# A change to a kernel

A Trainium2 kernel in Tile. Each change is traced through the code before it is run; then its result is given, and at the end why.

## The reference

~~~python
import numpy as np
import jax
import jax.numpy as jnp
def _softmax(x, axis=-1):
    return jax.nn.softmax(x, axis=axis)
def _gelu(x):
    return jax.nn.gelu(x, approximate=True)
def _silu(x):
    return jax.nn.silu(x)
def _sigmoid(x):
    return jax.nn.sigmoid(x)
def _layernorm(x, axis=-1, eps=1e-5):
    m = jnp.mean(x, axis=axis, keepdims=True)
    v = jnp.var(x, axis=axis, keepdims=True)
    return (x - m) / jnp.sqrt(v + eps)
def _scatter_add(tgt, idx, src, axis=0):
    return tgt.at[idx].add(src)
def _segment_sum(src, seg, n):
    return jax.ops.segment_sum(src, seg, n)
kernel_name = 'mk_adj_resnorm_d1_adj_256_13a3ee'
def setup_inputs(seed: int = 0):
    np.random.seed(seed)
    _w = jnp.asarray
    def _rec_inputs():
        import jax
        import jax.numpy as jnp
        _gk = jax.random.key(seed)
        x = 7.22e-05 + 1 * jax.random.normal(jax.random.fold_in(_gk, 1), (8, 4096, 256), jnp.float32)
        _w = (1.0 + jnp.arange(4096, dtype=jnp.float32)) ** -0.5
        _w = _w / _w.mean()
        _pij = jnp.clip(0.00195312 * _w[:, None] * _w[None, :], 0.0, 1.0)
        _a = jax.random.uniform(jax.random.fold_in(_gk, 2), (4096, 4096)) < _pij
        _a = jnp.logical_or(_a, jnp.swapaxes(_a, -1, -2))
        _a = jnp.logical_or(_a, jnp.eye(4096, dtype=bool))
        _af = _a.astype(jnp.float32)
        _af = _af * jax.random.uniform(jax.random.fold_in(_gk, 3), (4096, 4096), jnp.float32, 0.05, 0.119748)
        adj = _af
        return x, adj
    x, adj = _rec_inputs()
    def _L0_gnn_setup():
        import jax, jax.numpy as jnp
        import numpy as np
        B, N, F_IN, F_OUT = (8, 4096, 256, 256)
        key = jax.random.key(seed)
        k1, k2, k3 = jax.random.split(key, 3)
        H = jax.random.normal(k1, (B, N, F_IN), dtype=jnp.float32)
        W = jax.random.normal(k2, (F_IN, F_OUT), dtype=jnp.float32) * (1.0 / np.sqrt(F_IN))
        A = jax.random.normal(k3, (N, N), dtype=jnp.float32) * (1.414 * np.sqrt(2.0 / (N + N)))
        return {'H': H, 'W': W, 'A': A}
    _L0_gnn_all = _L0_gnn_setup()
    _L0_gnn_in = {k: v for k, v in _L0_gnn_all.items() if k in ('W', )}
    del _L0_gnn_all
    return {
        "x": x,
        "adj": adj,
        "L0_gnn_W": _L0_gnn_in["W"],
    }
def reference(x, adj, L0_gnn_W):
    import jax
    import jax.numpy as jnp
    def _L0_gnn_ref(H, W, A):
        import jax, jax.numpy as jnp
        import numpy as np
        B, N, F_IN, F_OUT = (8, 4096, 256, 256)
        HW = jnp.einsum('bnf,fo->bno', H, W)
        A_norm = jax.nn.relu((A + A.T) * 0.5)
        D = jnp.sum(A_norm, axis=1)
        D_safe = jnp.where(D > 0, D, 1.0)
        d_inv_sqrt = jnp.where(D > 0, D_safe ** (-0.5), 0.0)
        DAD = d_inv_sqrt[:, None] * A_norm * d_inv_sqrt[None, :]
        L_norm = jnp.eye(N, dtype=H.dtype) - DAD
        out = jnp.einsum('nm,bmo->bno', L_norm, HW)
        return jax.nn.relu(out)
    x = _layernorm(x + _L0_gnn_ref(x, L0_gnn_W, adj), axis=-1)
    return x
~~~

## The kernel

This version passes the check below. Parts that the changes do not touch are left out, as marked.

~~~python
from contextlib import ExitStack, nullcontext
import numpy as np
import concourse.bass as bass
import concourse.tile as tile
from concourse import mybir
from concourse.masks import make_identity
from concourse._compat import with_exitstack
F32 = mybir.dt.float32
AF = mybir.ActivationFunctionType
ALU = mybir.AluOpType
AX = mybir.AxisListType
BF16 = mybir.dt.bfloat16
I32 = mybir.dt.int32
U32 = mybir.dt.uint32
U8 = mybir.dt.uint8
UNITS = [
    (
        [(6, 6), (4, 14), (4, 28), (4, 20), (2, 34), (2, 12), (0, 0), (2, 4)],
        [(66, 2, 42), (204, 2, 24), (131, 2, 38), (37, 2, 40), (14, 2, 26), (13, 2, 0), (107, 2, 18), (30, 2, 32), (151, 2, 2)],
        (2, 36),
        [
            [(-1, 0, 0, 4)],
# ... lines 23 to 353 left out
SEQ = [*range(1, 10), 0, *range(10, 16)]
HUBS = [2] * 16
# ... lines 356 to 363 left out
):
    nc = tc.nc
    B, N, F = x.shape
    FO = w.shape[1]
    P = 128
    S = 512
    A = S // P
    NS = N // S
    NB = N // P
    FC = F // P
    G = B * FO
    NU = NB // 2
    Q = 64
    E = 32
    QU = P // E
    NE = 2 * QU
    HOLD = 10
    RING = 12
    TAIL = 4
    EPS = 1e-5
    FIRST = NE + 7
    NM = max(FIRST, *(len(kinds) for _, kinds, *_ in UNITS))
    NC = G // S
    M1 = NB + 1
    L = P // 2
    T = 2
    BLOCKS = [[1, NB - 2], *([T * u, T * u + 1] for u in range(1, NU - 1)), [NB - 1]]
    ALONE = 3
    def blocks(u):
        return len(BLOCKS[u])
    def woven(w):
        return 0 < w < NB // T - 1
    def rows_of(ap, m, bs=slice(None)):
        if not woven(m // T):
            return ap[bs, m * P : (m + 1) * P, :].rearrange("b p f -> p b f")
        return pair_of(ap, m // T, bs)[:, :, m % T, :]
    def pair_of(ap, w, bs):
        return ap[bs, w * T * P : (w + 1) * T * P, :].rearrange("b (p t) f -> p b t f", t=T)
    def firsts(u):
        return min(len(UNITS[u][1]), FIRST - NE)
    def groups(mask):
        return [g for g in range(NE) if mask >> g & 1]
    def halves_of(u):
        singles, kinds, (n, first), *_ = UNITS[u]
        runs = [(1 << g, n, at) for g, (n, at) in enumerate(singles)] + kinds
        runs.append(((1 << QU * blocks(u)) - 1, n, first))
        at = {k + i: mask for mask, n, k in runs for i in range(n)}
        assert sorted(at) == list(range(len(at))) and len(at) == sum(n for _, n, _ in runs)
        return [(at[2 * t], at.get(2 * t + 1, 0)) for t in range((len(at) + 1) // 2)]
    halves = [halves_of(u) for u in range(NU)]
    tiles = [len(h) for h in halves]
    def owner(u, t):
        top, bottom = halves[u][t]
        if top & (top - 1) == 0 and bottom & (bottom - 1) == 0:
            return ALONE
        m = top | bottom
        return 2 if m & 15 and m >> QU else int(m >> QU > 0)
    tmax = max(tiles)
    const = ctx.enter_context(tc.tile_pool(name="const", bufs=1))
    dram = ctx.enter_context(tc.tile_pool(name="dram", bufs=1, space=bass.MemoryType.DRAM))
    ident = const.tile([P, P], F32, name="ident")
    make_identity(nc, ident)
    w_sb = const.tile([P, FC, FO], F32, name="w_sb")
    nc.scalar.dma_start(w_sb, w.rearrange("(c p) o -> p c o", p=P))
    uses = const.tile([P, NB, N // E], U8, name="uses")
    part = const.tile([P, NB, NS], F32, name="part")
    neg_half = const.tile([P, NB], F32, name="neg_half")
    nc.vector.memset(neg_half, -0.5)
    e = const.tile([P, NB], F32, name="e")
    r = const.tile([P, NB], F32, name="r")
    minus_r = const.tile([P, NB], F32, name="minus_r")
    a_dram = dram.tile([NS * N + 1, S], F32, name="a_dram")
    g_dram = dram.tile([N + 1, G], F32, name="g_dram")
    psum = ctx.enter_context(tc.tile_pool(name="psum", bufs=4, space=bass.MemoryType.PSUM))
    ipool = ctx.enter_context(tc.tile_pool(name="ipool", bufs=2))
    zero = ipool.tile([NB, P], F32, tag="wide_0", name="zero", bufs=1)
# ... lines 440 to 442 left out
    def region(i, j):
        return a_dram[(i * NS + j) * S : (i * NS + j + 1) * S, :].rearrange("(p a) s -> p a s", a=A)
    lower = const.tile([P, P], BF16, name="lower")
    ones = const.tile([P, P], BF16, name="ones")
# ... lines 447 to 450 left out
    iota_q = const.tile([P, P], BF16, name="iota_q")
# ... lines 452 to 454 left out
    iota_p = const.tile([P, 1], F32, name="iota_p")
# ... lines 456 to 458 left out
    jval = const.tile([P, NB], F32, name="jval")
# ... lines 460 to 462 left out
    carry = const.tile([P, NM, M1], BF16, name="carry")
    nc.vector.memset(carry, 1.0)
    nc.vector.memset(carry[:, :, 0:1], 0.0)
    NT = NE + NM
# ... lines 467 to 476 left out
    def start_of(u, g, size):
        m = BLOCKS[u][g // QU]
        return (m // A * S * S + m % A * P + g % QU * E * (size == E)) // size
# ... lines 480 to 499 left out
    tables = const.tile([P, ends[-1]], I32, name="tables")
# ... lines 501 to 509 left out
    own = const.tile([P, NE, 2], F32, name="own")
# ... lines 511 to 514 left out
    over = const.tile([P, NU], F32, name="over")
    kinds_in = [const.tile([P, NM, M1], BF16, name=f"kinds_in_{n}") for n in range(2)]
    ahead_of = [const.tile([P, NM, M1], BF16, name=f"ahead_of_{n}") for n in range(2)]
    for n in range(2):
        nc.vector.memset(kinds_in[n][:, :, 0:1], 0.0)
    plan = {}
    def wide(k, name):
        return ipool.tile([P, NM, NB], F32, tag=name, name=f"{name}_{k}", bufs=1)
    def match(n, u, pat, k, masks, by):
        full = [P, k, NB]
        f = wide(f"{u}_{n}", "wide_0")[:, :k]
        beside = wide(f"{u}_{n}", "wide_1")[:, :k].bitcast(I32)
        nc.vector.tensor_tensor(
            beside, pat.unsqueeze(1).to_broadcast(full), masks.unsqueeze(2).to_broadcast(full), ALU.bitwise_and
# ... lines 529 to 532 left out
        best = ipool.tile([P, NB], F32, tag="best", name=f"best_{u}_{n}", bufs=1)
        nc.vector.tensor_reduce(best, f.rearrange("p k m -> p m k"), AX.X, ALU.max)
        nc.vector.tensor_scalar(best, best, 0.5, None, ALU.max)
        nc.vector.tensor_tensor(
            kinds_in[n][:, :k, 1:], f, best.unsqueeze(1).to_broadcast(full), ALU.is_equal
# ... lines 538 to 547 left out
    def patterns(u):
        def t(shape, name, dtype=F32, **kw):
            return ipool.tile(shape, dtype, tag=name, name=f"{name}_{u}", **kw)
        def weave(out, pairs_of, by):
            nc.vector.scalar_tensor_tensor(out, pairs_of[:, :, 1], by, pairs_of[:, :, 0], ALU.mult, ALU.add)
        used = wide(f"used_{u}", "wide_0").rearrange("p k m -> p (k m)")[:, : NE * NB]
        used = used.rearrange("p (s m) -> p s m", m=NB)
        nb = blocks(u)
# ... lines 556 to 563 left out
        for n, b in spans:
            diag = used[:, :, BLOCKS[u][b] : BLOCKS[u][b] + n]
            nc.vector.tensor_tensor(diag, diag, own[:, :, b : b + n], ALU.max)
        if HUBS[u]:
            nc.vector.memset(used[:, :, : HUBS[u]], 0.0)
        halved = wide(f"two_{u}", "wide_1")
        two = halved[:, :QU]
        weave(two, used.rearrange("p (b h) m -> p b h m", h=2), 2.0)
# ... lines 572 to 580 left out
        match(0, u, code, k, beyond[:, u, :k], weight[:, NM - k :])
        plan[u] = pat, code
    def ranks(n, k, q):
        nc.tensor.matmul(
            q, lhsT=ones, rhs=ahead_of[n][:, :k], start=True, stop=False, skip_group_check=True
        )
        nc.tensor.matmul(
            q[:, :, :NB],
            lhsT=lower,
            rhs=kinds_in[n][:, :k, 1:],
            start=False,
            stop=True,
            skip_group_check=True,
        )
    def count(u, q):
        k = NE + firsts(u)
        ranks(0, k, q[:, : k * M1].rearrange("p (k m) -> p k m", m=M1))
    def place(u, q):
        pat, code = plan[u]
        n = firsts(u)
        k, kk = NE + n, len(UNITS[u][1])
        q = q[:, : k * M1].rearrange("p (k m) -> p k m", m=M1)
        full = [P, k, NB]
        fits, at = wide(f"fits_{u}", "wide_0")[:, :k], wide(f"at_{u}", "wide_1")[:, :k]
        nc.vector.tensor_tensor(
            fits, q[:, :, :NB], limit[:, u, :k].unsqueeze(2).to_broadcast(full), ALU.is_le
# ... lines 607 to 610 left out
        def small(name):
            return ipool.tile([P, NM], F32, tag=name, name=f"{name}_{u}", bufs=1)
        left, begin = small("left"), small("begin")
        if n:
            nc.vector.tensor_tensor(begin[:, :n], q[:, NE:, NB], limit[:, u, NE:k], ALU.min)
        yield
        nc.vector.tensor_tensor(fits, fits, kinds_in[0][:, :k, 1:], ALU.mult)
        nc.vector.tensor_tensor(at, at, fits, ALU.mult)
        slot = ipool.tile([P, NB], F32, tag="slot", name=f"slot_{u}", bufs=3)
        nc.vector.tensor_reduce(slot, at.rearrange("p k m -> p m k"), AX.X, ALU.add)
        if n:
            nc.vector.tensor_sub(left[:, :n], limit[:, u, NE:k], begin[:, :n])
            nc.vector.tensor_add(begin[:, :n], begin[:, :n], base[:, u, NE:k])
        if kk > n:
            nc.vector.tensor_copy(left[:, n:kk], limit[:, u, k : NE + kk])
            nc.vector.tensor_copy(begin[:, n:kk], base[:, u, k : NE + kk])
        by = ipool.tile([P, NM], F32, tag="by", name=f"by_{u}", bufs=1)
        if kk:
            nc.vector.scalar_tensor_tensor(by[:, :kk], left[:, :kk], 0.0, weight[:, NM - kk :], ALU.is_gt, ALU.mult)
        yield
        taken = ipool.tile([P, NB], F32, tag="none", name=f"taken_{u}", bufs=1)
        nc.vector.tensor_scalar(taken, slot, 0.0, 512.0, ALU.is_gt, ALU.mult)
        open_ = ipool.tile([P, NB], I32, tag="open", name=f"open_{u}", bufs=1)
        nc.vector.tensor_add(open_, taken, code)
        match(1, u, open_, kk, beyond[:, u, NE : NE + kk], by[:, :kk])
        plan[u] = pat, slot, left, begin
    def count_more(u, q):
        k = len(UNITS[u][1])
        ranks(1, k, q[:, : k * M1].rearrange("p (k m) -> p k m", m=M1))
    def place_more(u, q):
        pat, slot, left, begin = plan[u]
        k = len(UNITS[u][1])
        q = q[:, : k * M1].rearrange("p (k m) -> p k m", m=M1)[:, :, :NB]
        full = [P, k, NB]
        fits, at = wide(f"fits2_{u}", "wide_0")[:, :k], wide(f"at2_{u}", "wide_1")[:, :k]
        nc.vector.tensor_tensor(fits, q, left[:, :k].unsqueeze(2).to_broadcast(full), ALU.is_le)
        nc.vector.tensor_tensor(at, q, begin[:, :k].unsqueeze(2).to_broadcast(full), ALU.add)
        nc.vector.tensor_tensor(fits, fits, kinds_in[1][:, :k, 1:], ALU.mult)
        nc.vector.tensor_tensor(at, at, fits, ALU.mult)
        more = ipool.tile([P, NB], F32, tag="best", name=f"more_{u}", bufs=1)
        nc.vector.tensor_reduce(more, at.rearrange("p k m -> p m k"), AX.X, ALU.add)
        nc.vector.tensor_add(slot, slot, more)
        none = ipool.tile([P, NB], F32, tag="none", name=f"none2_{u}", bufs=1)
        nc.vector.tensor_scalar(none, slot, 0.0, None, ALU.is_equal)
        rest = ipool.tile([P, M1], BF16, tag="rest", name=f"rest_{u}", bufs=2)
        nc.vector.memset(rest[:, 0:1], 0.0)
        nc.vector.scalar_tensor_tensor(rest[:, 1:], pat, 0.0, none, ALU.is_gt, ALU.mult)
        before = ipool.tile([P, M1], BF16, tag="before", name=f"before_{u}", bufs=2)
        nc.vector.tensor_tensor_scan(before, carry[:, 0], rest, 0.0, ALU.mult, ALU.add)
        plan[u] = slot, rest, before
        yield
    def count_rest(u, q):
        _, rest, before = plan[u]
        nc.tensor.matmul(q, lhsT=ones, rhs=before, start=True, stop=False, skip_group_check=True)
        nc.tensor.matmul(
            q[:, :NB], lhsT=lower, rhs=rest[:, 1:], start=False, stop=True, skip_group_check=True
        )
    def place_rest(u, q):
        slot, rest, _ = plan[u]
        room, first = (n * L for n in UNITS[u][2])
        nc.vector.tensor_scalar(over[:, u : u + 1], q[:, NB : NB + 1], float(room), None, ALU.is_gt)
        fits = ipool.tile([P, NB], F32, tag="best", name=f"fits1_{u}", bufs=1)
        nc.vector.scalar_tensor_tensor(fits, q[:, :NB], float(room), rest[:, 1:], ALU.is_le, ALU.mult)
        pos = ipool.tile([P, NB], F32, tag="pos1", name=f"pos1_{u}", bufs=1)
        nc.vector.scalar_tensor_tensor(pos, q[:, :NB], float(first), fits, ALU.add, ALU.mult)
        yield
        nc.vector.tensor_add(slot, slot, pos)
        ip = ipool.tile([P, NB], I32, tag="open", name=f"ip_{u}", bufs=1)
        nc.vector.tensor_scalar(ip, slot, -1.0, None, ALU.add)
        digit = ipool.tile([P, NB], I32, tag="digit", name=f"digit_{u}", bufs=1)
        at = ipool.tile([P, 2, NB], F32, tag="at", name=f"at_{u}", bufs=3)
        nc.vector.tensor_single_scalar(digit, ip, 7, ALU.arith_shift_right)
        nc.vector.tensor_copy(at[:, 0], digit)
        nc.vector.tensor_single_scalar(digit, ip, P - 1, ALU.bitwise_and)
        nc.vector.tensor_copy(at[:, 1], digit)
        plan[u] = at
    def spread(u, hot, val):
        at, n = plan[u], tiles[u]
        plan[u] = hot, val
        for m in range(0, NB, NB // 4):
            ms = slice(m, m + NB // 4)
            nc.vector.tensor_tensor(
                hot[:, ms],
                iota_q.unsqueeze(1).to_broadcast([P, NB // 4, P]),
                at[:, 1, ms].unsqueeze(2).to_broadcast([P, NB // 4, P]),
                ALU.is_equal,
            )
            if m % (NB // 2):
                yield
        inn = val[:, :, 1, :n]
        nc.vector.tensor_tensor(
            inn,
            iota_q[:, :n].unsqueeze(1).to_broadcast([P, NB, n]),
            at[:, 0, :].unsqueeze(2).to_broadcast([P, NB, n]),
            ALU.is_equal,
        )
        yield
        nc.vector.tensor_tensor(
            val[:, :, 0, :n], inn, jval.unsqueeze(2).to_broadcast([P, NB, n]), ALU.mult
        )
        yield
        nc.vector.tensor_scalar(inn, inn, iota_p, None, ALU.mult)
    def collect(u, pl):
        hot, val = plan[u]
        for m in range(NB):
            nc.tensor.matmul(
                pl,
                lhsT=hot[:, m],
                rhs=val[:, m, :, : tiles[u]],
                start=(m == 0),
                stop=(m == NB - 1),
                skip_group_check=True,
            )
            yield
    def index(u, pl):
        t = tiles[u]
        def small(name, dtype=F32, bufs=1):
            return ipool.tile([P, tmax], dtype, tag=name, name=f"{name}_{u}", bufs=bufs)[:, :t]
        low, gi = small("low"), small("gi", U32, 3)
        nc.vector.tensor_scalar(low, pl[:, 1, :], float(N), None, ALU.add)
        nc.vector.scalar_tensor_tensor(gi, pl[:, 0, :], float(P), low, ALU.mult, ALU.add)
        four, at, ai = small("four", I32), small("row"), small("ai", U32, 3)
        nc.vector.tensor_copy(four, pl[:, 0, :])
        nc.vector.tensor_single_scalar(four, four, 2, ALU.arith_shift_right)
        nc.vector.tensor_copy(at, four)
        nc.vector.scalar_tensor_tensor(at, at, float(NS * S - A), pl[:, 0, :], ALU.mult, ALU.add)
        nc.vector.scalar_tensor_tensor(at, pl[:, 1, :], float(A), at, ALU.mult, ALU.add)
        ts = slice(tiles_at[u], tiles_at[u] + t)
        nc.vector.scalar_tensor_tensor(low, at, 0.0, offset_of[:, ts], ALU.is_lt, ALU.mult)
        nc.vector.tensor_scalar(at, at, float(NS * N), None, ALU.add)
        if u == 0:
            other = ipool.tile([P, t], U32, tag="other", name="other", bufs=1)
            step = start_of(0, QU, P) - start_of(0, 0, P)
            also = small("also")
            nc.vector.tensor_scalar(also, at, float(NS * N), float(step), ALU.is_lt, ALU.mult)
            nc.vector.tensor_tensor(also, also, low, ALU.add)
            nc.vector.scalar_tensor_tensor(other, at, float(S // P), also, ALU.mult, ALU.add)
        nc.vector.tensor_tensor(at, at, scale_of[:, ts], ALU.mult)
        nc.vector.tensor_tensor(ai, at, low, ALU.add)
        plan[u] = (gi, ai, other) if u == 0 else (gi, ai)
    def run(steps):
        for _ in steps:
            pass
    with (
        tc.tile_pool(name="adj", bufs=4) as blocks_pool,
        tc.tile_pool(name="sym", bufs=3) as spool,
        tc.tile_pool(name="xin", bufs=2) as xpool,
        tc.tile_pool(name="stat1", bufs=2) as stat1,
        ExitStack() as holds,
    ):
        hpool = {
            m: holds.enter_context(tc.tile_pool(name=f"hold_{m}", bufs=1)) for m in range(NB - HOLD, NB)
        }
        strips = holds.enter_context(tc.tile_pool(name="strips", bufs=10))
        def load_adj(i, j):
            t = blocks_pool.tile([P, A, S], F32, tag="adj", name=f"adj_{i}_{j}")
            for w in range(A // T):
                lo = i * S + w * T * P
                order = "(p t) s -> p t s" if woven(lo // (T * P)) else "(t p) s -> p t s"
                nc.sync.dma_start(
                    t[:, w * T : (w + 1) * T], adj[lo : lo + T * P, j * S : (j + 1) * S].rearrange(order, t=T)
                )
            return t
        def columns(j, a):
            lo = a // T * T * P
            return slice(lo + a % T, lo + T * P, T) if woven((j * A + a) // T) else slice(a * P, (a + 1) * P)
        def symmetrise(i, j, tij, tji, sym):
            for a in range(A):
                pt = psum.tile([P, S], F32, tag="b0", name=f"tr_{i}_{j}_{a}")
                for c in range(A):
                    ins = nc.tensor.transpose(pt[:, c * P : (c + 1) * P], tji[:, c, columns(i, a)], ident)
                done_pe.append(ins.ins)
                ways = [woven(j * A // T + w) for w in range(A // T)]
                runs = [(0, S, ways[0])] if ways[0] == ways[1] else [(w * T * P, (w + 1) * T * P, ways[w]) for w in range(2)]
                for lo, hi, way in runs:
                    new, old, out_ = pt[:, lo:hi], tij[:, a, lo:hi], sym[:, a, lo:hi]
                    if way:
                        old = old.rearrange("p (w k t) -> p w t k", t=T, k=P)
                        new, out_ = (v.rearrange("p (w t k) -> p w t k", t=T, k=P) for v in (new, out_))
                    nc.vector.tensor_add(out_, new, old)
                yield
        def keep(i, j, sym, diag):
            nc.scalar.activation(sym, sym, AF.Relu, scale=0.5)
            rows = slice(i * A, (i + 1) * A)
            sums = stat1.tile([P, A, S // E], F32, tag="sums", name=f"sums_{i}_{j}", bufs=3)
            nc.vector.tensor_reduce(sums, sym.rearrange("p a (c q) -> p a c q", q=E), AX.X, ALU.add)
            ins = nc.gpsimd.tensor_scalar(
                uses[:, rows, j * S // E : (j + 1) * S // E], sums, 0.0, None, ALU.is_gt
            )
            flags.append(ins.ins)
            nc.vector.tensor_reduce(part[:, rows, j], sums, AX.X, ALU.add)
            nc.scalar.dma_start(region(i, j), sym)
            if i == j:
                for a in range(A):
                    nc.gpsimd.tensor_copy(diag[:, a, :], sym[:, a, a * P : (a + 1) * P])
        def degrees(i):
            ms = slice(i * A, (i + 1) * A)
            deg = stat1.tile([P, A], F32, tag="deg", name=f"deg_{i}")
            none = stat1.tile([P, A], F32, tag="none", name=f"none_{i}")
            nc.vector.tensor_reduce(deg, part[:, ms, :], AX.X, ALU.add)
            nc.vector.tensor_scalar(none, deg, 0.0, None, ALU.is_le)
            nc.vector.tensor_add(e[:, ms], deg, none)
            nc.gpsimd.tensor_tensor(r[:, ms], e[:, ms], neg_half[:, :A], ALU.pow)
            nc.vector.tensor_scalar(minus_r[:, ms], r[:, ms], -1.0, None, ALU.mult)
        def lower_diagonal(i, diag):
            ms = slice(i * A, (i + 1) * A)
            minus_e = stat1.tile([P, A], F32, tag="minus_e", name=f"minus_e_{i}")
            nc.vector.tensor_scalar(minus_e, e[:, ms], -1.0, None, ALU.mult)
            for a in range(A):
                nc.vector.scalar_tensor_tensor(
                    diag[:, a, :], ident, minus_e[:, a : a + 1], diag[:, a, :], ALU.mult, ALU.add
                )
                nc.gpsimd.dma_start(region(i, i)[:, a, a * P : (a + 1) * P], diag[:, a, :])
        held = {}
        lead = [psum.tile([P, S], F32, tag="b1", name=f"lead_{c}") for c in range(G // S)]
        done = []
        done_pe = []
        waiting = []
        loads = []
        def load(t, source):
            with tc.issue_after(loads[-1]) if loads else nullcontext():
                loads.append(nc.gpsimd.dma_start(t, source).ins)
        def fetch(m):
            t = strips.tile([P, P], F32, tag="strip", name=f"strip_{m}")
            load(t, region(m // A, 0)[:, m % A, :P])
            return t
        def multiply(m, g, strip):
            for c in range(G // S):
                nc.tensor.matmul(
                    lead[c],
                    lhsT=strip,
                    rhs=g[:, c * S : (c + 1) * S],
                    start=not done,
                    stop=len(done) == NB - 1,
                    skip_group_check=True,
                )
                yield
            done.append(m)
        def form(m, known, alone=False):
            H = B // 2
            xin = []
            for h in range(2):
                t = xpool.tile([P, H, F], F32, tag="xin", name=f"xin_{m}_{h}", bufs=3)
# ... lines 854 to 856 left out
                else:
                    nc.sync.dma_start(t, source)
                xin.append(t)
            xt = xpool.tile([P, B, FC, P], F32, tag="xt", name=f"xt_{m}", bufs=1)
            for b in range(0, B, 2):
                pt = psum.tile([P, 2, FC, P], F32, tag="b0", name=f"xtr_{m}_{b}")
# ... lines 863 to 867 left out
            if known:
                g = xpool.tile([P, G], F32, tag="g", name=f"gt_{m}")
            else:
                g = hpool[m].tile([P, G], F32, name=f"held_{m}")
            for b in range(0, B, 2):
                pg = psum.tile([P, 2 * FO], F32, tag="b0", name=f"pg_{m}_{b}")
                for k in range(2):
                    for c in range(FC):
# ... lines 876 to 881 left out
                        )
                done_pe.append(ins.ins)
                to = g[:, b * FO : (b + 2) * FO]
                if known:
# ... lines 886 to 889 left out
            if known:
                nc.scalar.dma_start(g_dram[m * P : (m + 1) * P, :], g)
                waiting.append((m, g, fetch(m)))
            else:
                held[m] = g
        def release(m):
            g = held.pop(m)
            if m % 2:
                nc.vector.tensor_scalar(g, g, r[:, m : m + 1], None, ALU.mult)
            else:
                nc.scalar.mul(g, g, r[:, m : m + 1])
            nc.scalar.dma_start(g_dram[m * P : (m + 1) * P, :], g)
            waiting.append((m, g, fetch(m)))
        diags = {}
        def release_all(i):
            for m in range(i * A, (i + 1) * A):
                if m in held:
                    release(m)
            lower_diagonal(i, diags.pop(i))
        known, early = [], list(range(NB - HOLD, NB))
        def quota(i, j):
            if i in (2, 3) and j == i:
                return 0
            return int(j > i or i > 3)
        due = []
        def run_due(flush=False):
            for d in due:
                d[0] -= 1
            while due and (flush or due[0][0] <= 0):
                _, fn, args = due.pop(0)
                fn(*args)
        begun_lists = {}
        def more(u):
            next(begun_lists[u], None)
        def bank(u, name):
            return psum.tile([P, NM * M1], F32, tag="b0", name=f"{name}_{u}")
        def count_place(u):
            q = bank(u, "q0")
            count(u, q)
            begun_lists[u] = place(u, q)
            more(u)
        def count_place_more(u):
            q = bank(u, "q1")
            count_more(u, q)
            begun_lists[u] = place_more(u, q)
            more(u)
        def count_place_rest(u):
            q = bank(u, "q2")
            count_rest(u, q[:, :M1])
            run(place_rest(u, q[:, :M1]))
        def collect_index(u):
            pl = psum.tile([P, 2, tiles[u]], F32, tag="b0", name=f"pl_{u}")
            run(collect(u, pl))
            index(u, pl)
        def begun_spread(u):
            hot = spool.tile([P, A, S], F32, tag="sym", name=f"hot_{u}")
            mixed = blocks_pool.tile([P, A, S], F32, tag="adj", name=f"mixed_{u}")
            n = NB * P
            yield from spread(
                u,
                hot.rearrange("p a s -> p (a s)")[:, : n // 2].bitcast(BF16).rearrange("p (m q) -> p m q", q=P),
                mixed.rearrange("p a s -> p (a s)")[:, : NB * tmax].bitcast(BF16).rearrange("p (m k t) -> p m k t", k=2, t=tmax),
            )
        for _ in form(early.pop(0), False):
            pass
        for i in range(NS):
            diag = stat1.tile([P, A, P], F32, tag="diag", name=f"diag_{i}")
            for j in range(i, NS):
# ... lines 958 to 960 left out
                parts = [(p, spool.tile([P, A, S], F32, tag="sym", name=f"sym_{p[0]}_{p[1]}")) for p in parts]
# ... lines 962 to 964 left out
                for _ in range(quota(i, j)):
                    if known:
                        beside.append(form(known.pop(0), True, i >= 4))
                    elif early:
                        beside.append(form(early.pop(0), False))
                for n, (p, sym) in enumerate(parts):
                    for _ in symmetrise(*p, sym):
# ... lines 972 to 995 left out
            if i == 1:
# ... lines 997 to 1001 left out
                for u, at in (first, 15), (second_, 28):
                    pieces = begun_spread(u)
                    due += [[at + k, next, (pieces, None)] for k in range(5)]
                    due.append([at + 5, collect_index, (u,)])
            due.sort(key=lambda d: d[0])
        run_due(True)
# ... lines 1008 to 1013 left out
    def evict(i, py, ypool):
        y = ypool.tile([P, B, FO], F32, tag="y", name=f"y_{i}", bufs=1)
        for c in range(G // S):
            nc.scalar.activation(
                y.rearrange("p b o -> p (b o)")[:, c * S : (c + 1) * S],
                py[c],
                AF.Relu,
                scale=minus_r[:, i : i + 1],
            )
        return y
    def moments(i, y, z, stat):
        nc.vector.tensor_add(z, z, y)
        return statistics(i, z, stat)
    def statistics(i, z, stat, tag=""):
        n = z.shape[1]
        stats = stat.tile([P, n, 6], F32, tag=f"stats{n}", name=f"stats_{i}{tag}")
        mv = stat.tile([P, n, 2], F32, tag=f"mv{n}", name=f"mv_{i}{tag}")
        rstd = stat.tile([P, n], F32, tag=f"rstd{n}", name=f"rstd_{i}{tag}")
        for b in range(n):
            nc.vector.bn_stats(stats[:, b, :], z[:, b, :])
        for b in range(n):
            nc.vector.bn_aggr(mv[:, b, :], stats[:, b, :])
        nc.vector.tensor_scalar(rstd, mv[:, :, 1], EPS, None, ALU.add)
        return mv, rstd
    def inverse_root(i, v, stat):
        n = v.shape[1]
        half = stat.tile([P, n], F32, tag="half", name=f"half_{i}")
        bits = stat.tile([P, n], I32, tag="bits", name=f"bits_{i}")
        root = stat.tile([P, n], F32, tag="root", name=f"root_{i}")
# ... lines 1043 to 1045 left out
        for _ in range(3):
# ... lines 1047 to 1050 left out
    def normalise(i, z, mv, rstd):
        for b in range(B):
            nc.vector.tensor_scalar(
                z[:, b, :],
                z[:, b, :],
                mv[:, b, 0:1],
                rstd[:, b : b + 1],
                ALU.subtract,
                ALU.mult,
            )
# ... lines 1061 to 1063 left out
    def steps_of(u):
        steps = [[(t, None, b, j, n) for t, b, j, n in step] for step in UNITS[u][3]]
        todo = [(t, g) for t, (top, bottom) in enumerate(halves[u]) for g in groups(top | bottom)]
        cells = [(t, b * QU + e) for step in steps for t, _, b, j, n in step for e in range(j, j + n) if t >= 0]
        assert sorted(todo) == sorted(cells)
        assert all(len({j for _, _, _, j, _ in step}) == len(step) for step in steps)
        return steps
    with (
        tc.tile_pool(name="res_0", bufs=1) as res_0,
        tc.tile_pool(name="res_1", bufs=1) as res_1,
        tc.tile_pool(name="ypool", bufs=2) as ypool,
        tc.tile_pool(name="rows", bufs=1) as apool,
        ExitStack() as gath,
    ):
        res = [
            pool.tile([P, T * B * F], F32, name=f"res{n}") for n, pool in enumerate((res_0, res_1))
        ]
        hubs = [
            gath.enter_context(tc.tile_pool(name=f"hub_{h}", bufs=1)).tile([P, G], F32, name=f"g_hub{h}")
            for h in range(max(HUBS))
        ]
        ring = [
            gath.enter_context(tc.tile_pool(name=f"gath_{k}", bufs=1)).tile([P, G], F32, name=f"g{k}")
            for k in range(RING)
        ]
        ring_rows = [apool.tile([P, 2 * P], F32, tag=f"a{k}", name=f"ga{k}") for k in range(RING)]
        hub_rows = [
            [apool.tile([P, 2 * P], F32, tag=f"h{h}{n}", name=f"gh{h}_{n}") for n in range(2)] for h in range(max(HUBS))
        ]
        lpool = gath.enter_context(tc.tile_pool(name="spread", bufs=1))
        stat = gath.enter_context(tc.tile_pool(name="stat", bufs=3))
# ... lines 1095 to 1108 left out
        def queue(engine):
            traced = reversed(nc.cur_bb.bb.instructions)
            return tc.issue_after(next(i for i in traced if i.engine == engines[engine]))
        def load_hub_rows(u):
            for h in range(HUBS[u]):
                at = hub_rows[h][SEQ.index(u) % 2]
                n = blocks(u) if u else 1
                for b in range(0, blocks(u), n):
                    m = BLOCKS[u][b]
                    cols = slice(m % A * P, (m % A + n) * P)
                    with queue("pool"):
                        nc.gpsimd.dma_start(at[:, b * P : (b + n) * P], region(h // A, m // A)[:, h % A, cols])
                got[u, -1 - h] = (at, hubs[h], 2)
        def gather(u, t, k):
            who = owner(u, t)
            at, gt = ring_rows[k], ring[k]
            gi, *ais = plan[u]
            parts = [(a_views[who], ais[0], at[:, : a_views[who].shape[1]])]
            if u == 0 and who == 2:
# ... lines 1128 to 1148 left out
        def gather_ahead():
            nonlocal asked
            while free and asked < len(order):
                gather(*order[asked], free.pop(0))
                asked += 1
            if asked == len(order) and not drained:
                drained.append(True)
                with queue("pool"):
                    nc.gpsimd.drain()
        later = []
        def after(n, fn, *args):
            later.append((n, fn, args))
        def run_later(by):
            ready = [l for l in later if l[0] <= by]
            later[:] = [(n - by, fn, args) for n, fn, args in later if n > by]
            for _, fn, args in ready:
                fn(*args)
        H = B // 2
        xr = {}
        def views(u, tile_of):
            if u is not None and woven(u):
                z = tile_of.rearrange("p (b t f) -> p b t f", b=B, t=T)
                return [z[:, :, t, :] for t in range(T)]
            z = tile_of.rearrange("p (t b f) -> p t b f", b=B, t=T)
            return [z[:, t] for t in range(T)]
        def ask_rows(u, n, engine):
            tile_of = res[(SEQ.index(u) + 1) % 2]
            for b, m in enumerate(BLOCKS[u]):
                xr[m] = views(u, tile_of)[b]
            if woven(u):
                bs = slice(n * H, (n + 1) * H)
                engine.dma_start(tile_of.rearrange("p (b t f) -> p b t f", b=B, t=T)[:, bs], pair_of(x, u, bs))
            elif n < blocks(u):
                m = BLOCKS[u][n]
                engine.dma_start(xr[m], rows_of(x, m))
        xr[0] = views(None, res[0])[0]
        nc.sync.dma_start(xr[0], rows_of(x, 0))
        for n in range(2):
            ask_rows(SEQ[0], n, nc.sync)
        for h in range(max(HUBS)):
            with queue("pool"):
                nc.gpsimd.dma_start(hubs[h], g_dram[h * P : (h + 1) * P, :])
# ... lines 1191 to 1195 left out
        py = {0: lead}
        gather_ahead()
        left = {}
        def finish_last(i):
            z, banks = xr.pop(i), py.pop(i)
            y = ypool.tile([P, B, FO], F32, tag="y", name=f"y_{i}", bufs=1)
            n = S // FO
            parts = [slice(c * n, (c + 1) * n) for c in range(G // S)]
            for c, bs in enumerate(parts):
                with queue("act"):
                    nc.scalar.activation(
                        y[:, bs].rearrange("p b o -> p (b o)"),
                        banks[c],
                        AF.Relu,
                        scale=minus_r[:, i : i + 1],
                    )
            with queue("pool"):
                nc.gpsimd.tensor_add(z[:, parts[0]], z[:, parts[0]], y[:, parts[0]])
            with queue("dve"):
                nc.vector.tensor_add(z[:, parts[1]], z[:, parts[1]], y[:, parts[1]])
            stats = []
            for c in range(len(parts) + 1):
                if c < len(parts):
                    if c == 2:
                        with queue("dve"):
                            nc.vector.tensor_add(z[:, parts[3]], z[:, parts[3]], y[:, parts[3]])
                    with queue("dve"):
                        mv, rstd = statistics(i, z[:, parts[c]], stat, f"_{c}")
                    if c == 0:
                        with queue("pool"):
                            nc.gpsimd.tensor_add(z[:, parts[2]], z[:, parts[2]], y[:, parts[2]])
                    with queue("pool"):
                        nc.gpsimd.tensor_tensor(rstd, rstd, neg_half[:, :n], ALU.pow)
                    stats.append((mv, rstd))
                if c == 0:
                    continue
                bs, (mv, rstd) = parts[c - 1], stats[c - 1]
                shift = stat.tile([P, n], F32, tag="shift", name=f"shift_{c - 1}")
                with queue("dve"):
                    nc.vector.scalar_tensor_tensor(shift, mv[:, :, 0], -1.0, rstd, ALU.mult, ALU.mult)
                for b in range(n):
                    nc.scalar.activation(
                        y[:, bs.start + b, :],
                        z[:, bs.start + b, :],
                        AF.Identity,
                        bias=shift[:, b : b + 1],
                        scale=rstd[:, b : b + 1],
                    )
                engine = nc.sync if c < len(parts) else nc.scalar
                engine.dma_start(rows_of(out, i, bs), y[:, bs])
        def finish(i):
            if i == NB - 1:
                while later:
                    run_later(1)
                while finished:
                    put()
                finish_last(i)
                return
            with queue("act"):
                y = evict(i, py.pop(i), ypool)
            def rest():
                z = xr.pop(i)
                with queue("dve"):
                    mv, var = moments(i, y, z, stat)
                with queue("dve"):
                    rstd = inverse_root(i, var, stat)
                in_turn(normalise, i, z, mv, rstd)
                w = i // T
                if not woven(w):
                    finished.append((rows_of(out, i), z))
                elif i % T:
                    whole = res[(SEQ.index(w) + 1) % 2].rearrange("p (b t f) -> p b t f", b=B, t=T)
                    for n in range(2):
                        bs = slice(n * H, (n + 1) * H)
                        finished.append((pair_of(out, w, bs), whole[:, bs]))
            after(2, rest)
        def put():
            if finished:
                to, z = finished.pop(0)
                with queue("sp"):
                    nc.sync.dma_start(to, z)
        def ask(u, n):
            with queue("act"):
                ask_rows(u, n, nc.scalar)
        ahead = {u: {k: SEQ[n + k] for k in (1, 2, 3, 4, 5) if n + k < NU} for n, u in enumerate(SEQ)}
        def prepare(u):
            if 2 in ahead[u]:
                v = ahead[u][2]
                in_turn(
                    run,
                    spread(
                        v,
                        lpool.tile([P, NB, P], BF16, tag="hot", name=f"hot_{v}", bufs=1),
                        lpool.tile([P, NB, 2, tmax], BF16, tag="val", name=f"val_{v}", bufs=1),
                    ),
                )
        def classify(u):
            if 5 in ahead[u]:
                in_turn(patterns, ahead[u][5])
        threads = []
        def lists(u, room):
            q0, q1, pr, pl = (psum.tile([P, S], F32, tag="b0", name=f"lists{k}_{u}") for k in range(4))
            pr = pr[:, :M1]
            reads = []
            with queue("pe"):
                if 3 in ahead[u]:
                    count_rest(ahead[u][3], pr)
                    reads.append(place_rest(ahead[u][3], pr))
                if 4 in ahead[u]:
                    count_more(ahead[u][4], q1)
                    reads.append(place_more(ahead[u][4], q1))
                if 5 in ahead[u]:
                    count(ahead[u][5], q0)
                    reads.append(place(ahead[u][5], q0))
            in_turn(lambda: [next(steps, None) for steps in reads])
            if 2 in ahead[u]:
                v = ahead[u][2]
                pl = pl[:, : 2 * tiles[v]].rearrange("p (k t) -> p k t", k=2)
                threads.append((collect(v, pl), -(-NB // room)))
            def read():
                thread(NB)
                if 2 in ahead[u]:
                    in_turn(index, v, pl)
                for steps in reads:
                    in_turn(run, steps)
            after(2 * max(1, room - 1), read)
        def thread(n=0):
            for steps, pace in threads:
                for _ in range(n or pace):
                    with queue("pe"):
                        next(steps, None)
            if n:
                threads.clear()
        def in_turn(fn, *args):
            with queue("dve"):
                fn(*args)
        finished = []
        finish(0)
        def product(u, op, c, first, last):
            t, h, b, j, w = op
            at, gt, who = got[u, t]
            rows = slice(0, P) if h is None else slice(h * L, (h + 1) * L)
            cols = slice(j * E, (j + w) * E)
            off = -cols.start if who == ALONE else b * P if who == 2 else 0
            with queue("pe"):
                return nc.tensor.matmul(
                    py[BLOCKS[u][b]][c][cols, :],
                    lhsT=at[rows, off + cols.start : off + cols.stop],
                    rhs=gt[rows, c * S : (c + 1) * S],
                    start=first,
                    stop=last,
                    skip_group_check=True,
                )
        flip = 0
        for q, (u, step) in enumerate(steps):
            new = q == 0 or steps[q - 1][0] != u
            if new:
                prepare(u)
                if 1 in ahead[u]:
                    load_hub_rows(ahead[u][1])
                after(4, classify, u)
                if q == 0:
                    after(8, put)
                else:
                    after(2, ask, u, 0)
                    after(6, ask, u, 1)
                    after(8, put)
                    after(12, put)
                left, begun = {}, set()
                for v, st in steps[q:]:
                    if v == u:
                        for _, _, b, j, w in st:
                            for e in range(j, j + w):
                                left[b, e] = left.get((b, e), 0) + 1
                for m in BLOCKS[u]:
                    py[m] = []
            touched = sorted({op[2] for op in step})
            for b in touched:
                if not py[BLOCKS[u][b]]:
                    py[BLOCKS[u][b]] = [
                        psum.tile([P, S], F32, tag=f"b{b}", name=f"py_{u}_{b}_{c}") for c in range(NC)
                    ]
            cells_of = {op: {(op[2], e) for e in range(op[3], op[3] + op[4])} for op in step}
            opens = {op: not cells & begun for op, cells in cells_of.items()}
            for op, cells in cells_of.items():
                for cell in cells:
                    left[cell] -= 1
                assert not opens[op] or op[4] == QU
                begun |= cells
            last = {op: not any(left[cell] for cell in cells) for op, cells in cells_of.items()}
            tiled = step[0][1] is not None
            turns = []
            for n in range(NC):
                for k, op in enumerate(step):
                    c = (n + (flip ^ op[1]) * NC // 2) % NC if tiled else n
                    if tiled and n >= NC // 2 and k == 0:
                        with queue("pe"):
                            turn = nc.tensor.nop()
                        tc.add_manual_dep(
                            turn.ins,
                            turns[n - NC // 2].ins.name,
                            mybir.DependencyInfo(mybir.DependencyClass.Sync, mybir.DependencyReason.DATA),
                            reason="the halves of the array change banks",
                        )
                    ins = product(u, op, c, opens[op], last[op])
                turns.append(ins)
            flip ^= tiled
            for t in dict.fromkeys(op[0] for op in step):
                uses_left[u, t] -= sum(op[0] == t for op in step)
                if t >= 0 and not uses_left[u, t]:
                    free.append(slot_of[u, t])
            gather_ahead()
            run_later(2)
            thread()
            for b in touched:
                if not any(left[b, e] for e in range(QU)):
                    if b == 0:
                        room = sum(v == u for v, _ in steps[q + 1 :]) - 1
                        after(2, lists, u, max(room, 1))
                    finish(BLOCKS[u][b])
        while later:
            run_later(1)
        while finished:
            put()
    anyf = ipool.tile([P, 1], F32, tag="anyf", name="anyf")
    nc.vector.tensor_reduce(anyf, over, AX.X, ALU.max)
    anyi = ipool.tile([P, 1], I32, tag="anyi", name="anyi")
    nc.vector.tensor_copy(anyi, anyf)
    short = nc.values_load(anyi[0:1, 0:1], min_val=0, max_val=1)
    with tc.If(short > 0):
        with (
            tc.tile_pool(name="full", bufs=2) as full,
            tc.tile_pool(name="ypool3", bufs=2) as ypool,
            tc.tile_pool(name="stat3", bufs=3) as stat,
        ):
            for i in range(NB):
                lt = full.tile([P, NB, P], F32, tag="l", name=f"l_{i}", bufs=2)
                for k in range(NS):
                    nc.sync.dma_start(
                        lt[:, k * A : (k + 1) * A], region(k, i // A)[:, :, i % A * P : (i % A + 1) * P]
                    )
                py = [psum.tile([P, S], F32, tag="b0", name=f"pz_{i}_{c}") for c in range(G // S)]
                for m in range(NB):
                    gt = full.tile([P, G], F32, tag="g", name=f"gf_{i}_{m}", bufs=4)
# ... lines 1440 to 1449 left out
                z = full.tile([P, B, F], F32, tag="z", name=f"z_{i}")
# ... lines 1451 to 1454 left out
_INS = ["x", "adj", "L0_gnn_W"]
_OUTS = [((8, 4096, 256), "float32")]
def kernel(**inputs):
# ... lines 1458 to 1464 left out
    for name in _INS:
        a = _np.ascontiguousarray(inputs[name])
        arrays[f"in_{name}_dram"] = a
        args.append(nc.dram_tensor(f"in_{name}_dram", a.shape, _mybir.dt.from_np(a.dtype), kind="ExternalInput").ap())
    for i, (shape, dtype) in enumerate(_OUTS):
        dt = _mybir.dt.from_np(_np.dtype(dtype))
        args.append(nc.dram_tensor(f"out_{i}_dram", shape, dt, kind="ExternalOutput").ap())
# ... lines 1472 to 1477 left out
~~~

## The check

Each version is built for the chip and then run in the instruction-level simulator with its race detector on. The run must end, and the outputs must be finite and agree with the reference within bounds. A version can fail by a data race, a semaphore race, a deadlock, NaN or inf, wrong values, a read of memory that it has not written, or a refusal by the build. The simulator fills memory that was never written with NaN and refuses most reads of bytes that still belong to an earlier tile. Tile gives a tile its slot at its first write; tiles of one tag take their slots in the order in which the code first writes them, while other ready work may be reordered; a deadlock over slots is found when the kernel is built.

## Change 1, to the kernel above

~~~diff
--- before.py
+++ after.py
@@ -726,6 +726,10 @@
         t = tiles[u]
         def small(name, dtype=F32, bufs=1):
             return ipool.tile([P, tmax], dtype, tag=name, name=f"{name}_{u}", bufs=bufs)[:, :t]
+        counts = wide(f"counts_{u}", "wide_0").rearrange("p k m -> p (k m)")[:, : 2 * t]
+        counts = counts.rearrange("p (k t) -> p k t", k=2)
+        nc.vector.tensor_copy(counts, pl)
+        pl = counts
         low, gi = small("low"), small("gi", U32, 3)
         nc.vector.tensor_scalar(low, pl[:, 1, :], float(N), None, ALU.add)
         nc.vector.scalar_tensor_tensor(gi, pl[:, 0, :], float(P), low, ALU.mult, ALU.add)
@@ -1311,14 +1315,14 @@
             if 2 in ahead[u]:
                 v = ahead[u][2]
                 pl = pl[:, : 2 * tiles[v]].rearrange("p (k t) -> p k t", k=2)
-                threads.append((collect(v, pl), -(-NB // room)))
+                threads.append((collect(v, pl), -(-NB // max(1, room - 1))))
             def read():
                 thread(NB)
                 if 2 in ahead[u]:
                     in_turn(index, v, pl)
                 for steps in reads:
                     in_turn(run, steps)
-            after(2 * max(1, room - 1), read)
+            after(2 * max(1, room - 2), read)
         def thread(n=0):
             for steps, pace in threads:
                 for _ in range(n or pace):
~~~

### Trace

1. The diff, in order.
 - `index`: a new tile `counts_{u}` of tag `wide_0` in `ipool`, F32 `[P, NM, NB]` with `bufs=1`, cut to `[P, 2, t]`. A VectorE `tensor_copy` fills it from the PSUM tile `pl`. The name `pl` is then rebound to it, so all later reads move to SBUF.
 - `lists`: the pace of `collect` becomes `-(-NB // max(1, room - 1))`.
 - `lists`: `read` is queued after `2 * max(1, room - 2)` instead of `2 * max(1, room - 1)`.

2. Shape and engine of the copy. NB = 4096/128 = 32, NE = 8 and FIRST = 15, so NM is at least 15 and the wide tile has at least 480 columns. The first entry of `UNITS` has 24 single halves, 18 of kinds and 2 of the rest: 44 halves, t = 22, so 2t = 44. `rearrange("p (k t) -> p k t", k=2)` gives `[P, 2, 22]`, the shape of `pl`. VectorE may read F32 from PSUM and write SBUF. The tag already holds this size, so no space is added. Later readers take `pl[:, 0, :]` and `pl[:, 1, :]`, both written in full by the copy. This closes.

3. Pace. For room = 8, the old pace is 4 and the new one is ceil(32/7) = 5. For room 1 it is 32 in both. `thread` calls `next(steps, None)`, which tolerates an exhausted generator, and `read` begins with `thread(NB)`, which issues whatever is left of the 32 matmuls. `index` is traced after the stop matmul. This closes.

4. Delay. `run_later(2)` takes 2 off per step, so `read` runs one step earlier when room is at least 3. `place_rest`, `place_more` and `place` have already had their first `next` inside `lists`. Moving the rest earlier alters where it is traced, not what it computes, and data dependencies still carry the order of the accesses. For room = 8 the reader comes after 6 steps against 7, and pace 5 gives 30 matmuls, with the rest flushed. This closes.

5. Who else holds `wide_0` when `index` runs? The users are `used`, the `f` of `match`, and the `fits` of `place` and of `place_more`. All share one slot. The question is whether one of them is alive across `index`.

6. `place_more` up to its first `yield`: `fits2` is written, multiplied and consumed through `at`, and `yield` comes only after `plan[u] = slot, rest, before`. Nothing wide is touched later. `place_rest` has no wide tile. These two close.

7. `place` up to its first `yield`: `fits, at = wide(f"fits_{u}", "wide_0")...`, then `nc.vector.tensor_tensor(fits, q[:, :, :NB], ...)` writes it. Lines 607 to 610 are left out, but after the `yield` stands `nc.vector.tensor_tensor(fits, fits, kinds_in[0][:, :k, 1:], ALU.mult)`, then `tensor_tensor(at, at, fits, ALU.mult)`. So `fits` is live over the suspension.

8. First trip. u = SEQ[0] = 1 and `ahead[1]` = {1:2, 2:3, 3:4, 4:5, 5:6}. When b = 0 of unit 1 completes, `lists(1, room)` traces `place(6)` to its first yield: `fits_6` owns the single `wide_0` slot. Later `read` runs `in_turn(index, 3, pl)` first, and only then `in_turn(run, steps)` for the three generators. Inside `index`, `counts_3` is first written while `fits_6` has readers still to come.

9. Could the scheduler move the readers of `fits_6` ahead of the copy? The slot is released only after all accessors of `fits_6`, so the copy waits for both multiplies. `in_turn` wraps each call in `queue("dve")`, which issues every VectorE instruction of that call behind the last VectorE one traced. For the generators that is, at the earliest, the final `nc.vector.tensor_tensor(ai, at, low, ALU.add)` of `index`, or a later one. Its operands `at` and `low` are computed from `pl`, now `counts_3`. The cycle is: copy needs the slot of `fits_6`; the release needs the multiplies of `place(6)`; those need `ai`; `ai` needs the copy. No reordering breaks it, and a bigger delay or room does not either, since `read` fixes the order.

10. Middle and late trips. The same pattern repeats while both `5 in ahead[u]` and `2 in ahead[u]`. Near the end, with no 5 ahead, `place` is absent and `counts` would be harmless. In the prologue, `collect_index` may also meet a suspended `place`, but part of the prologue's schedule is in lines 997 to 1001, left out; the verdict does not need it.

11. Weighing. Shapes, legality, pace and delay close. The slot cycle is certain in the first call of `lists` and is found at build. No simulator run is reached, so no race or stale read can come first. Forecast: a deadlock over the one `wide_0` slot between `counts_3` and `fits_6`.

Verdict before the run: it deadlocks (chance of passing: 3 in 100).

### Result

The version deadlocked.

~~~text
DeadlockException: Deadlock detected!
Tile wide_0_counts_3_5752 (needed by I-5753, InstTensorCopy from kernel.py::731) is waiting for a slot of tag 'wide_0' of pool 'ipool' (bufs=1); all of that tag's slots are held by wide_0_fits_6_5619.
Tile py_2_0_3_5863 (needed by I-5867, InstMatmult from kernel.py::1345) is waiting for a slot of tag 'b0' of pool 'psum' (bufs=4); all of that tag's slots are held by lists3_1_5591, py_2_0_0_5860, py_2_0_1_5861, py_2_0_2_5862.
If the tiles on a line above must be live at the same time, raise bufs= for their tag or give some of them another tag.
  line 1476, in kernel: with _tile.TileContext(nc) as tc:
~~~

## Trying a fix

Steps 7 to 9 found this: `counts_3` at I-5753 wants the only `wide_0` slot, held by suspended `fits_6`. `lists3_1`, the `pl` that the blocked copy must read, keeps `py_2_0_3` waiting. The repair must resume `place` before `index`; reordering `read` needs no extra SBUF.

~~~diff
--- before.py
+++ after.py
@@ -1319,8 +1319,8 @@
             def read():
                 thread(NB)
+                for steps in reads:
+                    in_turn(run, steps)
                 if 2 in ahead[u]:
                     in_turn(index, v, pl)
-                for steps in reads:
-                    in_turn(run, steps)
             after(2 * max(1, room - 2), read)
         def thread(n=0):
~~~

The last readers of `fits_6` and the `wide_0` tile of the second `match` are now traced before `counts_3`, so the `queue("dve")` edges follow the slot order. The resumed generators use none of `index`'s results, and `index` still ends within the same `read`, so `gather` finds its plan. No tile grows. The risk left is a second cycle over PSUM, or one from the earlier `read`; the prologue's uses of `wide_0` evidently did not block the build. Chance of passing: 87 in 100.

The patched version passed the check.

The run confirms the forecast: with the generators resumed before `index`, neither the cycle nor another fault shows in the simulator; the patched version was not run on a chip. The patch cures the fault and keeps the copy, the pace and the delay. Resuming `place` first is not the only repair: a tag of its own for `counts` would also break the slot cycle, at a cost in SBUF. It gives up `index`'s place ahead of the resumed generators in the VectorE order. The prologue's `collect_index` passed unpatched, but part of the prologue's schedule is left out, so why is not shown.

## Why change 1 failed

A tile of a `bufs=1` tag may be asked for only where the earlier tile's last uses can run without its results. `in_turn` adds order beyond the data: `queue("dve")` puts each call's VectorE work behind what is already traced, so the order of the calls in `read` decides.

Before the change `index` read `pl` straight from PSUM and asked for no `wide_0` slot, so the suspended `place` could be resumed after it.

On a chip. The build stops while the instructions are being ordered, so no program exists and nothing reaches a chip.

The trace in hindsight. The forecast of a deadlock was right, and steps 7, 8 and 9 decided it. The patched version fits them: it swaps only the two parts of `read`, and the build then finds an order.

Step 5 is false in "The users are `used`, the `f` of `match`, and the `fits` of `place` and of `place_more`": `zero` is also allocated with `tag="wide_0"`, so the printed lines show five. Nothing turned on it.

Step 10 left the prologue open because part of its schedule is left out. The failing build names no prologue copy, and the patched version passes with `collect_index` untouched, so none blocked there. Step 7 also met left-out lines, but the printed multiplies settle it.

To carry over. When a change allocates another tile of a `bufs=1` tag inside a function, check every generator suspended at that call: if a tile of that tag written before its `yield` is used again after it, and those uses must wait for any use of the new tile, the build deadlocks.
